# A change to a kernel

A Trainium2 kernel in raw Bass. Each change is traced through the code before it is run; then its result is given, and at the end why.

## The inputs

From the reference program:

~~~python
kernel_name = 'mk_adaln_d1_jaxref_r8_0dc757'
~~~

The reference program's inputs, by name, type and shape:

~~~text
L0_attn_x: float32 [8, 512, 256]
L0_attn_w_in: float32 [1280, 256]
L0_attn_w_out: float32 [256, 256]
L0_ffn_w_gate_up: float32 [2048, 256]
L0_ffn_w_proj: float32 [256, 1024]
L0_c: float32 [8, 256]
L0_wmod: float32 [256, 1536]
~~~

## The kernel

This version passes the check below. Parts that the changes do not touch are left out, as marked.

~~~python
import numpy as np
import concourse.bass as bass
from concourse import mybir
from contextlib import ExitStack
def adaln_attention_ffn_kernel(nc, x, w_in, w_out, w_gate_up, w_proj, c, wmod, gate_rows, out):
    fp32, fp16, bf16, i32 = mybir.dt.float32, mybir.dt.float16, mybir.dt.bfloat16, mybir.dt.int32
    ALU, ACT, AX = mybir.AluOpType, mybir.ActivationFunctionType, mybir.AxisListType
    P = 128
    B, S, D = x.shape
    HID = w_gate_up.shape[0] // 2
    NT = S // P
    NC = D // P
    NM = w_in.shape[0] // P
    NH = HID // P
    HEADS, CHUNK, GROUP = 16, 64, 64
# ... lines 16 to 30 left out
    with ctx:
        def sb(name, shape, dt=fp32):
            return ctx.enter_context(nc.sbuf_tensor(name, shape, dt))
        def sem(name):
            return ctx.enter_context(nc.semaphore(name))
        x_all = sb("x_all", [P, B, NT, D])
        ident = sb("ident", [P, P])
        ident16 = sb("ident16", [P, P], bf16)
# ... lines 39 to 42 left out
        win_hi = sb("win_hi", [P, NC, NM * P], fp16)
        win_lo = sb("win_lo", [P, NC, NM * P], fp16)
# ... lines 45 to 49 left out
        cols_p = sb("cols_p", [P, B, NM])
# ... lines 51 to 55 left out
        WU, WP = 2 * HID // P * D, D // P * HID
        WUNIT = 2 * S
# ... lines 58 to 64 left out
        row_peak = sb("row_peak", [P, NM])
        row_bits = sb("row_bits", [P, NM], i32)
        row_scale = sb("row_scale", [P, NM], i32)
        row_unscale = sb("row_unscale", [P, NM], i32)
        row_out = sb("row_out", [P, NM])
# ... lines 70 to 75 left out
        w_peak = sb("w_peak", [P, 1])
# ... lines 77 to 88 left out
        h2 = ffn_in[:, 1].rearrange("p (c s) -> p c s", s=S)
        h2_hi = ffn_in[:, 2, 0:S].bitcast(fp16).rearrange("p (c s) -> p c s", s=S)
        h2_lo = ffn_in[:, 2, S:2 * S].bitcast(fp16).rearrange("p (c s) -> p c s", s=S)
        now_h1 = sb("now_h1", [P, 2 * NC])
        now_p = sb("now_p", [P, NM])
# ... lines 94 to 106 left out
        QH = P // HD
# ... lines 108 to 126 left out
        def unit_raw(u, k):
            n = UNITS[u]
            at = n * WUNIT + k * S if n < 4 else WU + k * HID + (n - 4) * S
            return wraw[:, at:at + S].bitcast(bf16)
        def unit_space(at):
            return hidden_all[:, at // (6 * S), at % (6 * S):at % (6 * S) + S].bitcast(bf16)
        w_bf = [unit_space(at * S) for at in (0, 1, 2, 3, 8, 9)]
        wmag = [unit_raw(u, 0) for u in range(4)] + [unit_space(at * S) for at in (10, 11)]
        wscale = [unit_raw(u, 1) for u in range(6)]
        def unit_target(u, k):
# ... lines 137 to 139 left out
            first = 4 * (n - 4) + 2 * k
            return wprojT[:, first:first + 2, :].rearrange("p t d -> p (t d)")
        wmod_sb = ffn_in[:, :, :].rearrange("p a b -> p (a b)").rearrange("p (n m) -> p n m", m=6 * D)
        win = recur[:, :, :].rearrange("p a b -> p (a b)")[:, 0:NM * D].rearrange("p (m d) -> p m d", d=D)
# ... lines 144 to 147 left out
        ring = [ctx.enter_context(nc.psum_tensor(f"ring{n}", [P, S], fp32)) for n in range(4)]
        turn = [ctx.enter_context(nc.psum_tensor(f"turn{n}", [P, S], fp32)) for n in range(NC)]
        rows = [ctx.enter_context(nc.psum_tensor(f"rows{n}", [P, S], fp32)) for n in range(2)]
# ... lines 151 to 166 left out
        wraw_ps, wbf_ok, wmag_ok = sem("wraw_ps"), sem("wbf_ok"), sem("wmag_ok")
        wmean_ps, wscale_ok = sem("wmean_ps"), sem("wscale_ok")
        tern_ok, wsum_ps, wT_ok = sem("tern_ok"), sem("wsum_ps"), sem("wT_ok")
        scales_ps, nowf_first = sem("scales_ps"), sem("nowf_first")
        wpk_ok, wpk_ps = sem("wpk_ok"), sem("wpk_ps")
# ... lines 172 to 174 left out
        h1_act, h1_ok, h2_act, h2_ok = sem("h1_act"), sem("h1_ok"), sem("h2_act"), sem("h2_ok")
        proj_ps, proj_read = sem("proj_ps"), sem("proj_read")
# ... lines 177 to 179 left out
        qsum_ps, qms_ok, seed_ok, newton, qrs_ok, qrs_ps, q_scaled = (
            sem("qsum_ps"), sem("qms_ok"), sem("seed_ok"), sem("newton"), sem("qrs_ok"), sem("qrs_ps"), sem("q_scaled"))
        qwide_ok = sem("qwide_ok")
        y_ok, wo_ps, x1_ok, wga_ok = sem("y_ok"), sem("wo_ps"), sem("x1_ok"), sem("wga_ok")
        gate_ps, up_ps, silu_ok, hid_ok = sem("gate_ps"), sem("up_ps"), sem("silu_ok"), sem("hid_ok")
        hi_ok, lo_ok = sem("hi_ok"), sem("lo_ok")
        h2_last = sem("h2_last")
        gram_ps, hms_ok, hrs_ok = sem("gram_ps"), sem("hms_ok"), sem("hrs_ok")
        down_ps, f_scaled, out_ok, last_out = sem("down_ps"), sem("f_scaled"), sem("out_ok"), sem("last_out")
        WIN_ORDER = (A, K, V, G, Q)
        win_bank = ring[0:4] + rows[0:1]
        mod_bank = (rows[0], rows[1], rows[1])
        last_bank = rows[0:2] + ring[2:4]
        STEPS = 4
        LAST_TILES = ((0, 2), (2, 1), (3, 1))
        T2_AT = 6
        QSUM_AT = 0
        XN_AT, XN_TILES = 7, 2
        GATE_AT = (1, 2, 4)
        WIDEN_AT = 6
# ... lines 200 to 206 stand in the diff
            def load_wmod(n):
                sp.dma_start(wmod_sb[:, :, n * S:(n + 1) * S],
                             wmod[:, n * S:(n + 1) * S].rearrange("(n p) m -> p n m", p=P)).then_inc(wmod_in[n], 16)
            sp.dma_start(c_sb[:, :], c).then_inc(c_in, 16)
            sp.dma_start(win[:, :, :], w_in.rearrange("(n p) m -> p n m", p=P)).then_inc(win_in, 16)
            load_wmod(0)
            sp.dma_start(x_all[:, 0], x[0].rearrange("(n p) m -> p n m", p=P)).then_inc(x_in[0], 16)
            load_wmod(1)
            load_wmod(2)
            sp.dma_start(wraw[:, 0:WU].rearrange("p (n m) -> p n m", m=D),
                         w_gate_up.rearrange("(n p) m -> p n m", p=P)).then_inc(wu_in, 16)
            sp.dma_start(x_all[:, 1], x[1].rearrange("(n p) m -> p n m", p=P)).then_inc(x_in[1], 16)
            sp.dma_start(wraw[:, WU:].rearrange("p (n m) -> p n m", m=HID),
                         w_proj.rearrange("(n p) m -> p n m", p=P)).then_inc(wp_in, 16)
            sp.dma_start(wout[:, :, :], w_out.rearrange("(n p) m -> p n m", p=P)).then_inc(wout_in, 16)
            for b in range(2, B):
                sp.dma_start(x_all[:, b], x[b].rearrange("(n p) m -> p n m", p=P)).then_inc(x_in[b], 16)
            for n in range(2):
                sp.wait_ge(gc_ok, n + 1)
                sp.dma_start(gate_rows[n], gclamp[:, n]).then_inc(gates_stored, 16)
# ... lines 227 to 234 left out
            for n, (first, count) in enumerate(LAST_TILES):
                at = slice(first, first + count)
                sp.wait_ge(last_out, n + 1)
                sp.dma_start(x_rows[B - 1][:, at], x_all[:, B - 1, at]).then_inc(stored, 16)
# ... lines 239 to 252 left out
        def _(pool):
# ... lines 254 to 262 left out
            pool.affine_select(out=ident[:, :], in_=ones[:, :], compare_op=ALU.is_equal, fill=0.0, base=0,
# ... lines 264 to 271 left out
            for g in range(P // GROUP):
                at = slice(g * GROUP, (g + 1) * GROUP)
                pool.wait_ge(blocks_ok, g + 1)
                pool.memset(block_mean[at, at], 0.5 / GROUP).then_inc(blocks_ok, 1)
# ... lines 276 to 280 left out
            def query_norm(b):
# ... lines 282 to 284 left out
                for k in range(3):
                    at = n0 + 1 + k * STEPS
                    pool.wait_ge(newton, at)
                    pool.tensor_tensor(nt_a[:, :], q_rs[:, :], q_rs[:, :], ALU.mult).then_inc(newton, 1)
                    pool.wait_ge(newton, at + 1)
                    pool.tensor_tensor(nt_b[:, :], nt_a[:, :], q_nms[:, :], ALU.mult).then_inc(newton, 1)
                    pool.wait_ge(newton, at + 2)
                    pool.tensor_tensor(nt_a[:, :], nt_b[:, :], newton_add[:, :].to_broadcast([P, QN]), ALU.add).then_inc(newton, 1)
                    pool.wait_ge(newton, at + 3)
# ... lines 294 to 340 left out
        def _(act):
            act.wait_ge(c_in, 16)
            act.activation(c_act[:, :], c_sb[:, :], ACT.Silu).then_inc(c_silu, 1)
            act.wait_ge(row_scales, 1)
            for kind in WIN_ORDER:
                m = 2 * kind + 1
                act.activation(win[:, m, :], win[:, m, :], ACT.Copy,
                               scale=row_scale[:, m:m + 1].bitcast(fp32)).then_inc(win_scaled[1], 1)
            def mod_rows(n):
                act.wait_ge(mod_ps, n + 1)
                act.activation(mod[:, 2 * n:2 * n + 2, :].rearrange("b k d -> b (k d)"), mod_bank[n][0:B, :],
                               ACT.Copy).then_inc(mod_ok, 1)
            def win_high(j):
                kind = WIN_ORDER[j]
                act.wait_ge(win_ps, j + 1)
                act.activation(win_hi[:, :, 2 * kind * P:2 * (kind + 1) * P].rearrange("p c (m k) -> p m c k", k=P),
                               win_bank[j][:, :].rearrange("p (m c k) -> p m c k", c=NC, k=P),
                               ACT.Copy).then_inc(winhi_ok, 1)
            def round_unit(u, banks):
# ... lines 360 to 365 stand in the diff
                act.wait_ge(wmean_ps, u + 1)
                for k in range(2):
                    ins = act.activation(wscale[u][:, k * S:(k + 1) * S], banks[k][:, :], ACT.Copy)
                ins.then_inc(wscale_ok, 1)
            def store_unit(u):
                act.wait_ge(wsum_ps, u + 1)
                for k in range(2):
                    ins = act.activation(unit_target(u, k), TARGET_BANKS[u][k][:, :], ACT.Copy)
                ins.then_inc(wT_ok, 1)
            def modulate_half(h, hh, hh_hi, now, done):
                act.activation(hh[:, h], turn[h][:, :], ACT.Identity, bias=now[:, NC + h:NC + h + 1],
                               scale=now[:, h:h + 1]).then_inc(done, 1)
                act.activation(hh_hi[:, h], turn[h][:, :], ACT.Identity, bias=now[:, NC + h:NC + h + 1],
                               scale=now[:, h:h + 1]).then_inc(done, 1)
            def take(now, table, b, done):
                act.activation(now[:, :], row_of(table, b), ACT.Copy).then_inc(done, 1)
            def modulate1(b):
                if not isinstance(b, int) or b > 0:
                    take(now_h1, cols_h1, b, nowh_ok)
# ... lines 385 to 388 left out
            def evacuate(b, n):
                m = ORDER[n]
                kind, h = m // NC, m % NC
                act.wait_ge(proj_ps, b * NM + n + 1)
                src, scale = ring[n % 4][:, :], now_p[:, m:m + 1]
                if kind == A:
                    ins = act.activation(decay[:, h], src, ACT.Tanh, bias=one_col[:, 0:1], scale=scale)
                elif kind == K:
                    ins = act.activation(kv[:, h], src, ACT.Tanh, scale=scale)
                elif kind == V:
                    ins = act.activation(v_t[:, h], src, ACT.Copy, scale=scale)
                elif kind == G:
                    ins = act.activation(gate[:, h], src, ACT.Tanh, scale=scale)
                else:
                    act.activation(q_sq[:, h], src, ACT.Square, scale=scale)
                    ins = act.activation(q_t[:, h], src, ACT.Copy, scale=scale)
                ins.then_inc(proj_read, 1)
# ... lines 406 to 408 left out
            def projections(b, f):
                take_projection_scales(b)
                for n in range(NM):
                    evacuate(b, n)
                    if T2_AT - 1 <= n < T2_AT - 1 + NC:
                        if n == T2_AT - 1:
                            act.wait_ge(nowf_ok, f + 1)
                            act.wait_ge(t2_ps, f + 1)
                        modulate_half(n - T2_AT + 1, h2, h2_hi, now_f, h2_act)
            def query_ms(b):
                act.wait_ge(qsum_ps, b + 1)
                act.activation(q_nms[:, :], rows[0][:, 0:QN], ACT.Identity, bias=one_col[:, 2:3], scale=-0.5 / HD)
                act.activation(q_ms[:, :], rows[0][:, 0:QN], ACT.Identity, bias=one_col[:, 1:2],
                               scale=1.0 / HD).then_inc(qms_ok, 1)
            def query_widen(b):
                act.wait_ge(qrs_ok, b + 1)
                act.activation(q_rs_wide[:, :].rearrange("p (q e) -> p q e", e=HD),
                               q_rs[:, :].unsqueeze(2).to_broadcast([P, QN, HD]), ACT.Copy).then_inc(qwide_ok, 1)
            def silu(f, m):
                act.wait_ge(gate_ps, f * NH + m + 1)
                act.activation(silu_g[:, m % 2], ring[2 * ((m + 1) % 2)][:, :], ACT.Silu,
                               scale=now_f[:, 2 * NC:2 * NC + 1]).then_inc(silu_ok, 1)
            def high(f, m):
                act.wait_ge(hid_ok, f * NH + m + 1)
                act.activation(hid_hl[:, m, :, 0], hid[:, m].rearrange("p (t c) -> p t c", c=P),
                               ACT.Copy).then_inc(hi_ok, 1)
# ... lines 435 to 442 stand in the diff
                        high(f, m - 1)
                    if m == QSUM_AT and b is not None:
                        query_ms(b)
                    if m == WIDEN_AT and b is not None:
                        query_widen(b)
                high(f, NH - 1)
                if following is not None:
                    modulate1(following)
                if not isinstance(f, int) or f < B - 1:
                    act.wait_ge(hid_ok, (f + 1) * NH)
                    act.wait_ge(hms_ok, f + 1)
                    take(now_f, cols_f, f + 1, nowf_ok)
            mod_rows(0)
            for j in range(5):
                win_high(j)
            act.wait_ge(cols_ok, 1)
            modulate1(0)
            mod_rows(1)
            act.wait_ge(cols_ok, 2)
            take_projection_scales(0)
            for n in range(NM):
# ... lines 464 to 481 stand in the diff
                evacuate(1, n)
            scale_unit(3, rows)
# ... lines 484 to 507 stand in the diff
            ffn(0, 1, 2, first=True)
            with act.Fori(2, B - 1) as i:
                projections(i, i - 1)
                ffn(i - 1, i, i + 1)
            projections(B - 1, B - 2)
            ffn(B - 2, B - 1)
            act.wait_ge(nowf_ok, B)
            act.wait_ge(t2_ps, B)
            modulate_half(0, h2, h2_hi, now_f, h2_act)
            ffn(B - 1)
        @block.vector
        def _(dve):
            own = [0]
            def link(ins):
                own[0] += 1
                ins.then_inc(v_setup, 1)
                dve.wait_ge(v_setup, own[0])
            def exp_to_scale(dst, bits, k):
                link(nc.vector.tensor_scalar(dst, bits, -1.0, (k + 254) * EXP1, ALU.mult, ALU.add))
            def modulation_peaks(n):
                k_c, k_s = (CA, CB)[n], (SA, SB)[n]
                link(dve.tensor_scalar(mod[:, k_c], mod[:, k_c], 1.0, None, ALU.add))
                dve.tensor_reduce(peak[:, 2 * n:2 * n + 1], mod[:, k_c], AX.X, ALU.max, apply_absolute_value=True)
                link(dve.tensor_reduce(peak[:, 2 * n + 1:2 * n + 2], mod[:, k_s], AX.X, ALU.max,
                                       apply_absolute_value=True))
                dve.tensor_tensor(peak_diag[:, 2 * n:2 * n + 2], ident[0:B, 0:B].unsqueeze(1).to_broadcast([B, 2, B]),
                                  peak[:, 2 * n:2 * n + 2].unsqueeze(2).to_broadcast([B, 2, B]),
                                  ALU.mult).then_inc(peak_ok, 1)
            def modulation_powers(n):
                dve.wait_ge(peaks_ps, n + 1)
                link(dve.tensor_copy(modT[:, 4 * n:4 * n + 4, :].rearrange("p k b -> p (k b)"), rows[1][:, 0:4 * B]))
                link(dve.tensor_copy(peaks[:, 2 * n:2 * n + 2, :].rearrange("p k b -> p (k b)"),
                                     rows[1][:, 4 * B:6 * B]))
# ... lines 541 to 548 left out
            dve.tensor_copy(ident16[:, :], ident[:, :])
            for k in range(2):
                dve.tensor_scalar(pick[:, k], ident[:, :], (1.0 + k) / HID, None, ALU.mult)
            dve.wait_ge(cT_ps, 1)
            dve.tensor_copy(cT[:, :, :].rearrange("p n b -> p (n b)"), turn[0][:, 0:NC * B]).then_inc(cT_ok, 1)
            dve.wait_ge(win_in, 16)
            link(dve.tensor_reduce(row_peak[:, :], win[:, :, :], AX.X, ALU.max, apply_absolute_value=True))
# ... lines 556 to 566 left out
            def ln_combine(k, b, tiles=range(NT)):
# ... lines 568 to 574 left out
                at = slice(tiles[0], tiles[-1] + 1)
                dve.tensor_scalar(var_eps[:, k, at], meanvar[:, k, at, 1], LN_EPS, None,
# ... lines 577 to 588 left out
            def low_parts(n, hh, hh_hi, hh_lo, act_done, done, halves=range(NC)):
                for h in halves:
                    dve.wait_ge(act_done, (n * NC + h + 1) * 2)
                    dve.tensor_tensor(hh_lo[:, h], hh[:, h], hh_hi[:, h], ALU.subtract).then_inc(done, 1)
            def recurrence_prefix(b, halves=range(NC)):
                for h in halves:
                    dve.wait_ge(proj_read, b * NM + h + 1)
# ... lines 596 to 603 left out
            def key_value(b):
                for h in range(NC):
                    dve.wait_ge(proj_read, b * NM + 5 + h)
# ... lines 607 to 623 left out
            def gate_memory(b, h):
                if h == 0:
                    dve.wait_ge(proj_read, b * NM + 8)
# ... lines 627 to 635 left out
            def query_scale(b):
                dve.wait_ge(proj_read, b * NM + NM)
                for h in range(NC):
                    dve.wait_ge(qrs_ps, b * NC + h + 1)
                    dve.tensor_tensor(q_t[:, h], turn[h][:, :], q_t[:, h], ALU.mult).then_inc(q_scaled, 1)
# ... lines 641 to 653 left out
            def first_residual(b, halves=range(2)):
                for n in halves:
                    dve.wait_ge(wo_ps, b * 2 + n + 1)
                    xs = x_of(b)[:, 2 * n:2 * n + 2]
                    dve.tensor_tensor(xs, xs, ring[2 + n][:, :].rearrange("p (t d) -> p t d", d=D),
                                      ALU.add).then_inc(x1_ok, 1)
            def second_ln(b):
                dve.wait_ge(x1_ok, 2 * b + 2)
                dve.memset(tick[0:1, 0:1], 0.0)
                ln_statistics(1, b)
            def hidden(f, m):
                dve.wait_ge(silu_ok, f * NH + m + 1)
                dve.wait_ge(up_ps, f * NH + m + 1)
                dve.scalar_tensor_tensor(hid[:, m], ring[2 * ((m + 1) % 2) + 1][:, :],
# ... lines 668 to 673 left out
            def hidden_squares(f, tiles=range(NT)):
                for t in tiles:
                    if t % 2 == 0:
                        dve.wait_ge(gram_ps, f * 2 + t // 2 + 1)
                    gram = ring[t // 2][:, (t % 2) * 2 * P:(t % 2 + 1) * 2 * P]
# ... lines 679 to 689 left out
            def scale_ffn(f):
                dve.wait_ge(hrs_ok, f + 1)
                for t in range(NT):
                    if t % 2 == 0:
                        dve.wait_ge(down_ps, f * NT + t + 2)
                    scale_tile(f, t, rows[t // 2][:, (t % 2) * D:(t % 2 + 1) * D])
# ... lines 696 to 703 left out
            link(dve.tensor_scalar(row_out[:, A * NC:(G + 1) * NC], row_unscale[:, A * NC:(G + 1) * NC].bitcast(fp32),
                                   0.5, None, ALU.mult))
            normalise(0, 0, xn1)
            modulation_powers(0)
            for h in range(NC):
                dve.tensor_tensor(cols_h1[:, :, h], modT[:, 2 + h], s1, ALU.mult)
                link(dve.tensor_tensor(cols_h1[:, :, NC + h], modT[:, h], s1, ALU.mult))
            dve.tensor_copy(now_h1[:, :], cols_h1[:, 0]).then_inc(cols_ok, 1)
            dve.tensor_tensor(cols_p[:, :, :], row_out[:, :].unsqueeze(1).to_broadcast([P, B, NM]),
                              u1.unsqueeze(2).to_broadcast([P, B, NM]), ALU.mult).then_inc(cols_ok, 1)
            def win_low(j):
                kind = WIN_ORDER[j]
                at = slice(2 * kind * P, 2 * (kind + 1) * P)
                dve.wait_ge(winhi_ok, j + 1)
                dve.tensor_tensor(win_lo[:, :, at].rearrange("p c (m k) -> p m c k", k=P),
                                  win_bank[j][:, :].rearrange("p (m c k) -> p m c k", c=NC, k=P),
                                  win_hi[:, :, at].rearrange("p c (m k) -> p m c k", k=P),
                                  ALU.subtract).then_inc(winlo_ok, 1)
            for j in range(3):
                win_low(j)
# ... lines 724 to 734 stand in the diff
                dve.tensor_tensor(mag, mag, w, ALU.subtract).then_inc(tern_ok, 1)
            def ffn_tiles(f, b=None, following=None, first=False):
                for m in range(NH):
                    hidden(f, m)
                    if m == 0 and b is not None:
                        query_seed(b)
                        gate_memory(b, 0)
                    if m in GATE_AT and b is not None:
                        n = 1 + GATE_AT.index(m)
                        if n == 2:
                            gate_memory(b, 1)
                        else:
                            gate_value(n // 2)
                    if m == GW_AT and b is not None:
                        gate_weights(b)
# ... lines 750 to 755 stand in the diff
                    if following is not None and m == XN_AT:
                        normalise(0, following, xn1, range(XN_TILES))
                low(f, NH - 1)
                if following is not None:
                    normalise(0, following, xn1, range(XN_TILES, NT))
            def step(b, f, last=False):
                if not last:
                    first_ln(b + 1)
                first_residual(f)
                second_ln(f)
                normalise(1, f, xn2)
                recurrence_prefix(b)
                low_parts(f, h2, h2_hi, h2_lo, h2_act, h2_ok)
                recurrence(b)
                ffn_tiles(f, b, None if last else b + 1)
                query_scale(b)
                combine(b)
                if not last:
                    hidden_squares(f)
                    low_parts(b + 1, h1, h1_hi, h1_lo, h1_act, h1_ok)
                    scale_ffn(f)
            def scale_peak():
                dve.wait_ge(wpk_ps, 1)
                dve.tensor_reduce(w_peak1[:, :], ring[1][0:1, 128:256], AX.X, ALU.max).then_inc(wpk_ok, 1)
            def hidden_powers():
                dve.wait_ge(wpk_ps, 2)
                dve.tensor_copy(w_peak_all[:, :], ring[1][:, 256:257]).then_inc(wpk_ok, 1)
                dve.wait_ge(wpk_ok, 3)
                link(dve.tensor_tensor(bound[:, 2], peaks[:, 2], peaks[:, 3], ALU.add))
                link(dve.tensor_scalar(bound[:, 2], bound[:, 2], w_peak_all[:, 0:1], N_LN * N_LN * TERN_MAX, ALU.mult, ALU.mult))
                link(dve.tensor_scalar(bound[:, 2], bound[:, 2], 2.0 ** -14, None, ALU.max))
                link(dve.tensor_scalar(bound_bits[:, 2], bound[:, 2].bitcast(i32), EXP_MASK, None, ALU.bitwise_and))
                exp_to_scale(pow2[:, 2], bound_bits[:, 2], 6)
                sG = pow2[:, 2].bitcast(fp32)
                link(dve.tensor_tensor(hid_scale[:, :], sG, sG, ALU.mult))
                link(dve.tensor_tensor(hid_scale2[:, :], hid_scale[:, :], hid_scale[:, :], ALU.mult))
                dve.tensor_copy(cols_f[:, :, 2 * NC], u2)
                dve.tensor_tensor(cols_f[:, :, 2 * NC + 1], u2, hid_scale[:, :], ALU.mult)
# ... lines 794 to 800 stand in the diff
            recurrence(0)
# ... lines 802 to 813 stand in the diff
                dve.tensor_tensor(cols_f[:, :, h], modT[:, 6 + h], s2, ALU.mult)
                dve.tensor_tensor(cols_f[:, :, NC + h], modT[:, 4 + h], s2, ALU.mult).then_inc(cols_ok, 1)
            query_scale(0)
            dve.wait_ge(gates_in[0], 16)
# ... lines 818 to 835 stand in the diff
                dve.wait_ge(x_in[b], 16)
            ffn_tiles(0, 1, 2, first=True)
            query_scale(1)
            combine(1)
            hidden_squares(0)
            low_parts(2, h1, h1_hi, h1_lo, h1_act, h1_ok)
            dve.wait_ge(gates_in[1], 16)
            scale_ffn(0)
            with dve.Fori(2, B - 1) as i:
                step(i, i - 1)
            step(B - 1, B - 2, last=True)
            f = B - 1
            for n in range(2):
                tiles = range(2 * n, 2 * n + 2)
                first_residual(f, (n,))
                dve.wait_ge(x1_ok, 2 * f + n + 1)
                for t in tiles:
                    ln_tile(1, f, t)
                ln_combine(1, f, tiles)
# ... lines 855 to 860 left out
            for dst in (h2, h2_hi):
                dve.tensor_scalar(dst[:, 1], turn[1][:, :], now_f[:, 1:2], now_f[:, NC + 1:NC + 2],
                                  ALU.mult, ALU.add).then_inc(h2_last, 1)
            low_parts(f, h2, h2_hi, h2_lo, h2_act, h2_ok, range(1))
            dve.wait_ge(h2_last, 2)
            dve.tensor_tensor(h2_lo[:, 1], h2[:, 1], h2_hi[:, 1], ALU.subtract).then_inc(h2_ok, 1)
# ... lines 867 to 870 left out
            for first, count in LAST_TILES:
                for t in range(first, first + count):
                    dve.wait_ge(down_ps, f * NT + t + 1)
                    scale_tile(f, t, last_bank[t][:, 0:D])
                dve.wait_ge(f_scaled, f * NT + first + count)
                xs = x_all[:, f, first:first + count]
                dve.tensor_tensor(xs, xs, ffn_g[:, first:first + count], ALU.add).then_inc(last_out, 1)
        @block.tensor
        def _(pe):
            pe.wait_ge(ident_ok, 1)
            pe.wait_ge(c_silu, 1)
            for h in range(NC):
                mm = pe.transpose(turn[0][:, h * B:(h + 1) * B], c_act[:, h * P:(h + 1) * P], ident[0:B, 0:B])
            mm.then_inc(cT_ps, 1)
            pe.wait_ge(cT_ok, 1)
            def modulation(n):
                pe.wait_ge(wmod_in[n], 16)
                for h in range(NC):
                    mm = pe.matmul(mod_bank[n][0:B, :], cT[:, h, :], wmod_sb[:, h, n * S:(n + 1) * S],
                                   start=(h == 0), stop=(h == NC - 1))
                mm.then_inc(mod_ps, 1)
            def turn_win(j):
                for which in range(2):
                    pe.wait_ge(win_scaled[which], j + 1)
                for k in range(4):
                    m, h = 2 * WIN_ORDER[j] + k // 2, k % 2
                    mm = pe.transpose(win_bank[j][:, k * P:(k + 1) * P], win[:, m, h * P:(h + 1) * P], ident[:, :])
                mm.then_inc(win_ps, 1)
            def turn_modulation(n):
                pe.wait_ge(peak_ok, n + 1)
                for i, k in enumerate(((SA, CA), (SB, CB))[n]):
                    for h in range(NC):
                        at = (2 * i + h) * B
                        pe.transpose(rows[1][:, at:at + B], mod[:, k, h * P:(h + 1) * P], ident[0:B, 0:B])
                pe.matmul(rows[1][:, 4 * B:6 * B], ones[0:B, :],
                          peak_diag[:, 2 * n:2 * n + 2, :].rearrange("b k c -> b (k c)"),
                          start=True, stop=True).then_inc(peaks_ps, 1)
            def turn_tokens(src, done, tiles=range(NT)):
                for h in range(NC):
                    for t in tiles:
                        mm = pe.transpose(turn[h][:, t * P:(t + 1) * P], src[:, t, h * P:(h + 1) * P], ident[:, :])
                if tiles[-1] == NT - 1:
                    mm.then_inc(done, 1)
# ... lines 914 to 919 left out
            def project_tile(b, n):
                m, k = ORDER[n], 0
                for h in range(NC):
                    if n == 0:
                        pe.wait_ge(h1_ok, b * NC + h + 1)
                    w_hi, w_lo = win_hi[:, h, m * P:(m + 1) * P], win_lo[:, h, m * P:(m + 1) * P]
                    for w, r in ((w_hi, h1_hi), (w_hi, h1_lo), (w_lo, h1_hi)):
                        mm = pe.matmul(ring[n % 4][:, :], w, r[:, h, :], start=(k == 0), stop=(k == 5))
                        k += 1
                mm.then_inc(proj_ps, 1)
            def project(b, f):
                pe.wait_ge(hms_ok, b - 1)
                for n in range(NM):
                    if n == T2_AT:
                        ln_turn2(f)
                    if n >= 4:
                        pe.wait_ge(proj_read, b * NM + n - 3)
                    elif n >= 2:
                        pe.wait_ge(x1_ok, f * 2 + n - 1)
                    project_tile(b, n)
            def query_sums(b):
                pe.wait_ge(proj_read, b * NM + NM)
                for j in range(NT):
                    for h in range(NC):
                        at = (j * NC + h) * QH
                        mm = pe.matmul(rows[0][:, at:at + QH], q_sq[:, h, j * P:(j + 1) * P], head_sum[:, :],
                                       start=True, stop=True)
                mm.then_inc(qsum_ps, 1)
            def query_spread(b):
                pe.wait_ge(qwide_ok, b + 1)
                for h in range(NC):
                    for j in range(NT):
                        at = (j * NC + h) * P
                        mm = pe.transpose(turn[h][:, j * P:(j + 1) * P], q_rs_wide[:, at:at + P], ident[:, :])
                    mm.then_inc(qrs_ps, 1)
            def output_projection(b):
                for t in range(NT):
                    for h in range(NC):
                        if t == 0:
                            pe.wait_ge(y_ok, b * NC + h + 1)
                            if h == 0:
                                pe.wait_ge(wga_ok, b + 1)
                        mm = pe.matmul(ring[2 + t // 2][:, (t % 2) * D:(t % 2 + 1) * D], q_t[:, h, t * P:(t + 1) * P],
                                       wout_ga[:, h, :], start=(h == 0), stop=(h == NC - 1))
                    if t % 2:
                        mm.then_inc(wo_ps, 1)
            def gate_up(f, m, b=None):
                if m < 2 and b is not None:
                    pe.wait_ge(proj_read, b * NM + 8 + 2 * m)
# ... lines 969 to 971 left out
                for which, done in ((0, gate_ps), (1, up_ps)):
                    k, at = 0, (which * NH + m) * P
                    for h in range(NC):
                        if m == 0 and which == 0:
                            pe.wait_ge(h2_ok, f * NC + h + 1)
                        for r in (h2_hi, h2_lo):
                            mm = pe.matmul(ring[2 * ((m + 1) % 2) + which][:, :], wguT[:, h, at:at + P], r[:, h, :],
                                           start=(k == 0), stop=(k == 3))
                            k += 1
                    mm.then_inc(done, 1)
            def square_sums(n):
                for t in (2 * n, 2 * n + 1):
                    for m in range(NH):
                        mm = pe.matmul(ring[n][:, (t % 2) * 2 * P:(t % 2 + 1) * 2 * P], hid_hl[:, m, t, 0],
                                       hid_hl[:, m, t].rearrange("p k c -> p (k c)"),
                                       start=(m == 0), stop=(m == NH - 1))
                mm.then_inc(gram_ps, 1)
            def down_part(f, t, m, dst):
                for part in range(2):
                    mm = pe.matmul(dst, hid_hl[:, m, t, part], wprojT[:, m, :],
                                   start=(m == 0 and part == 0), stop=(m == NH - 1 and part == 1))
                if m == NH - 1:
                    mm.then_inc(down_ps, 1)
            def down(f, tiles, parts=range(NH)):
                for t in tiles:
                    for m in parts:
# ... lines 998 to 1000 left out
                        down_part(f, t, m, rows[t // 2][:, (t % 2) * D:(t % 2 + 1) * D])
            def turn_unit(u, banks):
                n = UNITS[u]
                pe.wait_ge(wu_in if n < 4 else wp_in, 16)
                for k in range(2):
                    for j in range(4):
                        if n < 4:
                            at = n * WUNIT + j * D + k * P
                        else:
                            at = WU + (j % 2) * HID + (4 * (n - 4) + 2 * k + j // 2) * P
                        mm = pe.transpose(banks[k][:, j * P:(j + 1) * P], wraw[:, at:at + P], ident[:, :])
                mm.then_inc(wraw_ps, 1)
            def mean_unit(u, banks):
                pe.wait_ge(wmag_ok, u + 1)
                for k in range(2):
                    mm = pe.matmul(banks[k][:, :], block_mean[:, :], wmag[u][:, k * S:(k + 1) * S], start=True, stop=True)
                mm.then_inc(wmean_ps, 1)
            def sum_unit(u):
                pe.wait_ge(tern_ok, u + 1)
                for k in range(2):
                    bank, at = TARGET_BANKS[u][k], slice(k * S, (k + 1) * S)
                    pe.matmul(bank[:, :], ident16[:, :], w_bf[u][:, at], start=True, stop=False)
                    mm = pe.matmul(bank[:, :], ident16[:, :], wmag[u][:, at], start=False, stop=True)
                mm.then_inc(wsum_ps, 1)
            def gather_scales():
                pe.wait_ge(tern_ok, 4)
# ... lines 1027 to 1033 stand in the diff
                query_spread(b)
                down(f, (0, 1))
                pe.wait_ge(q_scaled, b * NC + NC)
                ln_turn1(b + 1)
                square_sums(0)
                square_sums(1)
                down(f, (2, 3))
            modulation(0)
            for j in range(2):
                turn_win(j)
            turn_modulation(0)
            for j in range(2, 4):
                turn_win(j)
            pe.wait_ge(mod_ok, 1)
            turn_win(4)
            ln_turn1(0)
            pe.wait_ge(cols_ok, 1)
            modulation(1)
            pe.wait_ge(sel_ok, 2)
            pe.wait_ge(blocks_ok, 3)
            pe.wait_ge(mod_ok, 2)
            for n in range(NM):
                if n < 4 or n == 8:
                    pe.wait_ge(winlo_ok, 5 if n == 8 else n + 1)
                if n >= 4:
                    pe.wait_ge(proj_read, n - 3)
                project_tile(0, n)
                if n == 2:
                    pe.wait_ge(winlo_ok, 5)
                    turn_unit(0, rows)
                elif n == 5:
                    pe.wait_ge(wbf_ok, 2)
                    turn_unit(1, rows)
            pe.wait_ge(proj_read, 8)
            mean_unit(0, ring[2:4])
            mean_unit(1, turn)
            pe.wait_ge(wbf_ok, 4)
            query_sums(0)
            pe.wait_ge(wscale_ok, 2)
            ln_turn1(1)
            turn_unit(2, ring[0:2])
            modulation(2)
            pe.wait_ge(wout_in, 16)
            for h in range(NC):
                for m in range(NC):
                    mm = pe.transpose(ring[2][:, h * D + m * P:h * D + (m + 1) * P], wout[:, m, h * P:(h + 1) * P],
                                      ident[:, :])
            mm.then_inc(wout_ps, 1)
            pe.wait_ge(qms_ok, 1)
            pe.wait_ge(mod_ok, 3)
            mean_unit(2, rows)
            pe.wait_ge(h1_act, 2 * NC * 2)
            turn_unit(3, turn)
            pe.wait_ge(wbf_ok, 6)
            for n in range(2):
                project_tile(1, n)
            pe.wait_ge(wscale_ok, 3)
            turn_modulation(1)
            pe.wait_ge(woutT_ok, 1)
            project_tile(1, 2)
            pe.wait_ge(wbf_ok, 8)
            query_spread(0)
            project_tile(1, 3)
            pe.wait_ge(cols_ok, 2 + NC)
            mean_unit(3, rows)
# ... lines 1099 to 1138 stand in the diff
                    else:
                        pe.wait_ge(wT_ok, 5)
                    sum_unit(4 + SUM_AT.index(m))
            pe.wait_ge(wT_ok, 6)
            ffn_out(0, 1)
            output_projection(1)
            def attend_and_expand(b):
                project(b, b - 1)
                for m in range(NH):
                    gate_up(b - 1, m, b)
                    if m == QSUM_AT:
                        query_sums(b)
            with pe.Fori(2, B - 1) as i:
                attend_and_expand(i)
                ffn_out(i - 1, i)
                output_projection(i)
            attend_and_expand(B - 1)
            query_spread(B - 1)
            down(B - 2, (0, 1))
            output_projection(B - 1)
# ... lines 1159 to 1202 left out
~~~

## The check

Each version is built for the chip and then run in the instruction-level simulator with its race detector on. The run must end, and the outputs must be finite and agree with the reference within bounds. A version can fail by a data race, a semaphore race, a deadlock, NaN or inf, wrong values, a read of memory that it has not written, or a refusal by the build. The simulator fills memory that was never written with NaN and refuses most reads of bytes that still belong to an earlier tile.

## Change 1, to the kernel above

~~~diff
--- before.py
+++ after.py
@@ -200,7 +200,7 @@
         GW_AT = 6
         LN_AT = 2
         TERN_AT, SUM_AT = (1, 3), (3, 5)
-        TARGET_BANKS = (rows, rows, turn, turn, rows, rows)
+        TARGET_BANKS = (rows, turn, rows, turn, rows, rows)
         block = ctx.enter_context(nc.Block())
         @block.sync
         def _(sp):
@@ -360,6 +360,7 @@
                 act.wait_ge(wraw_ps, u + 1)
                 for k in range(2):
                     act.activation(w_bf[u][:, k * S:(k + 1) * S], banks[k][:, :], ACT.Copy).then_inc(wbf_ok, 1)
+            def magnitude(u):
                 act.wait_ge(wbf_ok, 2 * u + 2)
                 act.activation(wmag[u], w_bf[u], ACT.Abs, scale=2.0).then_inc(wmag_ok, 1)
             def scale_unit(u, banks):
@@ -435,8 +436,8 @@
             def ffn(f, b=None, following=None, first=False):
                 for m in range(NH):
                     silu(f, m)
-                    if first and m == 0:
-                        scale_unit(5, turn)
+                    if first and m < 2:
+                        scale_unit(4 + m, turn)
                     if first and m in SUM_AT:
                         store_unit(4 + SUM_AT.index(m))
                     if m >= 1:
@@ -464,18 +465,22 @@
                 evacuate(0, n)
                 if n == 3:
                     round_unit(0, rows)
+                    magnitude(0)
                 elif n == 6:
                     round_unit(1, rows)
+                    magnitude(1)
             scale_unit(0, ring[2:4])
             scale_unit(1, turn)
             query_ms(0)
             modulate1(1)
             mod_rows(2)
             round_unit(2, ring[0:2])
+            magnitude(2)
             scale_unit(2, rows)
             act.wait_ge(wout_ps, 1)
             act.activation(woutT[:, :, :].rearrange("p c m -> p (c m)"), ring[2][:, :], ACT.Copy, scale=0.5).then_inc(woutT_ok, 1)
             round_unit(3, turn)
+            magnitude(3)
             take_projection_scales(1)
             query_widen(0)
             for n in range(4):
@@ -484,24 +489,24 @@
             for n in range(4, 6):
                 evacuate(1, n)
             store_unit(0)
-            for n in range(6, 8):
+            store_unit(1)
+            for n in range(6, 9):
                 evacuate(1, n)
-            store_unit(1)
             store_unit(2)
-            for n in range(8, NM):
-                evacuate(1, n)
+            evacuate(1, 9)
+            store_unit(3)
             act.wait_ge(gc_ok, 2)
             act.wait_ge(peaks_ps, 2)
             round_unit(4, rows)
-            store_unit(3)
             act.wait_ge(cols_ok, 2 + NC)
             act.activation(now_f[:, 0:2 * NC], cols_f[:, 0, 0:2 * NC], ACT.Copy).then_inc(nowf_first, 1)
             act.wait_ge(nowf_first, 1)
             act.wait_ge(t2_ps, 1)
             for h in range(NC):
                 modulate_half(h, h2, h2_hi, now_f, h2_act)
-            scale_unit(4, rows)
-            round_unit(5, rows)
+            round_unit(5, ring[2:4])
+            magnitude(4)
+            magnitude(5)
             act.wait_ge(cols_ok, 2 + NC + 1)
             act.activation(now_f[:, 2 * NC:], cols_f[:, 0, 2 * NC:], ACT.Copy).then_inc(nowf_ok, 1)
             act.wait_ge(nowf_ok, 1)
@@ -724,11 +729,13 @@
             low_parts(0, h1, h1_hi, h1_lo, h1_act, h1_ok)
             for j in range(3, 5):
                 win_low(j)
-            def ternary(u):
-                w, mag, scl = w_bf[u], wmag[u], wscale[u]
+            def compare(u):
+                mag, scl = wmag[u], wscale[u]
                 dve.wait_ge(wscale_ok, u + 1)
                 link(dve.tensor_scalar(scl, scl, SCALE_MIN, None, ALU.max))
                 link(dve.tensor_tensor(mag, mag, scl, ALU.is_gt))
+            def ternary(u):
+                w, mag, scl = w_bf[u], wmag[u], wscale[u]
                 link(dve.tensor_tensor(mag, mag, scl, ALU.mult))
                 link(dve.scalar_tensor_tensor(mag.bitcast(i32), w.bitcast(i32), SIGNS, mag.bitcast(i32),
                                               ALU.bitwise_and, ALU.bitwise_or))
@@ -750,6 +757,7 @@
                     if first and m == LN_AT:
                         first_ln(following)
                     if first and m in TERN_AT:
+                        compare(4 + TERN_AT.index(m))
                         ternary(4 + TERN_AT.index(m))
                     if m >= 1:
                         low(f, m - 1)
@@ -794,7 +802,7 @@
                 dve.tensor_scalar(cols_f[:, :, 2 * NC + 2], hid_scale2[:, :], RMS_EPS, None, ALU.mult).then_inc(cols_ok, 1)
             def peak_of_scales():
                 dve.wait_ge(scales_ps, 1)
-                dve.tensor_reduce(w_peak[:, :], ring[0][:, 0:64], AX.X, ALU.max).then_inc(wpk_ok, 1)
+                dve.tensor_reduce(w_peak[:, :], ring[1][:, 0:64], AX.X, ALU.max).then_inc(wpk_ok, 1)
             recurrence_prefix(0)
             dve.wait_ge(x_in[1], 16)
             first_ln(1)
@@ -802,12 +810,15 @@
             for h in range(NC):
                 gate_half(0, h)
             normalise(0, 1, xn1)
+            compare(0)
             query_seed(0)
             ternary(0)
+            compare(1)
             ternary(1)
             low_parts(1, h1, h1_hi, h1_lo, h1_act, h1_ok)
             dve.wait_ge(mod_ok, 3)
             modulation_peaks(1)
+            compare(2)
             ternary(2)
             modulation_powers(1)
             for h in range(NC):
@@ -818,18 +829,18 @@
             dve.wait_ge(woutT_ok, 1)
             gate_weights(0)
             combine(0)
+            compare(3)
             ternary(3)
             first_residual(0)
             second_ln(0)
+            peak_of_scales()
             recurrence_prefix(1, range(1))
             normalise(1, 0, xn2)
-            peak_of_scales()
             recurrence_prefix(1, range(1, NC))
             scale_peak()
-            low_parts(0, h2, h2_hi, h2_lo, h2_act, h2_ok, range(1))
             key_value(1)
-            low_parts(0, h2, h2_hi, h2_lo, h2_act, h2_ok, range(1, NC))
             hidden_powers()
+            low_parts(0, h2, h2_hi, h2_lo, h2_act, h2_ok)
             for h in range(NC):
                 memory_scan(1, h)
             for b in range(2, B):
@@ -1027,7 +1038,7 @@
                 for u in range(4):
                     for j in range(8):
                         at = (u * 8 + j) * 2
-                        mm = pe.matmul(ring[0][:, at:at + 2], wscale[u][:, j * P:(j + 1) * P], ident16[:, 0:P:GROUP],
+                        mm = pe.matmul(ring[1][:, at:at + 2], wscale[u][:, j * P:(j + 1) * P], ident16[:, 0:P:GROUP],
                                        start=True, stop=True)
                 mm.then_inc(scales_ps, 1)
             def ffn_out(f, b):
@@ -1099,40 +1110,45 @@
             for n in range(4, 6):
                 pe.wait_ge(proj_read, NM + n - 3)
                 project_tile(1, n)
+            pe.wait_ge(proj_read, NM + 4)
+            output_projection(0)
             pe.wait_ge(wscale_ok, 4)
             sum_unit(0)
+            sum_unit(1)
             for n in range(6, 8):
                 pe.wait_ge(proj_read, NM + n - 3)
+                pe.wait_ge(x1_ok, n - 5)
                 project_tile(1, n)
+            pe.wait_ge(proj_read, NM + 6)
+            gather_scales()
+            project_tile(1, 8)
             pe.wait_ge(wT_ok, 1)
-            sum_unit(1)
+            sum_unit(2)
+            pe.wait_ge(wpk_ok, 1)
+            project_tile(1, 9)
+            pe.wait_ge(wT_ok, 2)
+            sum_unit(3)
+            pe.wait_ge(wT_ok, 3)
+            turn_unit(4, rows)
             pe.wait_ge(proj_read, NM + 8)
-            output_projection(0)
-            sum_unit(2)
-            for n in range(8, NM):
-                project_tile(1, n)
-            pe.wait_ge(wT_ok, 2)
-            turn_unit(4, rows)
-            pe.wait_ge(wT_ok, 3)
-            sum_unit(3)
+            turn_unit(5, ring[2:4])
             pe.wait_ge(proj_read, NM + NM)
-            gather_scales()
+            pe.transpose(ring[1][0:1, 128:256], w_peak[:, :], ident[:, :]).then_inc(wpk_ps, 1)
             pe.wait_ge(wT_ok, 4)
             ln_turn2(0)
-            pe.wait_ge(wpk_ok, 1)
-            pe.transpose(ring[1][0:1, 128:256], w_peak[:, :], ident[:, :]).then_inc(wpk_ps, 1)
-            mean_unit(4, rows)
-            pe.wait_ge(wscale_ok, 5)
-            turn_unit(5, rows)
             pe.wait_ge(wpk_ok, 2)
             pe.matmul(ring[1][:, 256:257], ones[0:1, :], w_peak1[:, :], start=True, stop=True).then_inc(wpk_ps, 1)
+            pe.wait_ge(wbf_ok, 12)
             for m in range(NH):
                 if m == 1:
                     pe.wait_ge(wpk_ok, 3)
                 gate_up(0, m, 1)
                 if m == 0:
+                    mean_unit(4, turn)
+                    query_sums(1)
+                elif m == 1:
+                    pe.wait_ge(wscale_ok, 5)
                     mean_unit(5, turn)
-                    query_sums(1)
                 elif m in SUM_AT:
                     if m == SUM_AT[0]:
                         pe.wait_ge(qms_ok, 2)
~~~

### Trace

1. The hunks, in order.
 - `TARGET_BANKS`: units 0 to 3 become rows, turn, rows, turn; units 4 and 5 stay on rows.
 - ACT: `round_unit` loses its Abs tail, now `magnitude(u)` (wbf_ok, wmag_ok).
 - ACT `ffn`: `scale_unit(4, turn)` at m=0 and `scale_unit(5, turn)` at m=1.
 - ACT setup: `magnitude` calls added, stores reordered, `scale_unit(4, rows)` dropped, `round_unit(5, ring[2:4])`.
 - DVE: `ternary` split into `compare` and `ternary`; calls placed anew; the scale peak is read from ring[1]; `peak_of_scales` and `low_parts(0, h2…)` move.
 - PE: `gather_scales` writes ring[1]; the run from project tiles 4, 5 to the first gate_up loop is reordered; mean units 4 and 5 both use turn.

2. `magnitude(u)` waits `wbf_ok >= 2u+2`. Units 0 to 3 call it straight after `round_unit`, as before. For units 4 and 5 both rounds come first: wbf_ok reaches 10, then 12, then the waits for 10 and 12. Can another increment satisfy the wait for 10 early? All wbf_ok increments come from ACT, and the Trainium skill (PSUM) states that the ScalarE queue is strict FIFO; unit 4's copies are increments 9 and 10. Abs stays bf16 SBUF to SBUF. Closed.

3. `compare(u)` waits `wscale_ok >= u+1`, then links the max and the is_gt; `ternary(u)` starts with the product of mag and scl. Each link waits on v_setup. The calls run compare(0), query_seed(0), ternary(0), compare(1), ternary(1), compare(2), ternary(2), compare(3), ternary(3), and for 4 and 5 the pair at m=1 and m=3. Each ternary has its compare before it. The names w, mag and scl are bound in both functions. Moving compare(0) ahead of query_seed(0) asks for wscale_ok 1, which ACT gives before query_ms(0). No cycle.

4. PE after tiles 4 and 5 of batch 1: `proj_read >= NM+4`, so the evacuations of n=2, 3 (ring[2], ring[3]) are done. `output_projection(0)` then writes ring[2] and ring[3]. It needs y_ok and wga_ok, from DVE combine(0) and gate_weights(0), which stand before compare(3); of their inputs, woutT_ok and query_spread(0) come from earlier ACT and PE work, and gates_in[0] from a DMA of the sync engine. Then n=6 waits x1_ok 1 and n=7 waits x1_ok 2, so DVE has read ring[2] and ring[3] before they are overwritten. x1_ok comes from first_residual(0), behind ternary(3), which needs wscale_ok 4 from `scale_unit(3, rows)`; mean_unit(3, rows) was issued earlier. It progresses.

5. Banks of the sums. sum_unit(0) writes rows after wscale_ok 4, so scale_unit(3) has read them. sum_unit(1) writes turn: its last contents are query_spread(0), read by query_scale(0), and PE has passed y_ok from the later combine. sum_unit(2) writes rows after wT_ok 1 (store 0). sum_unit(3) writes turn after wT_ok 2 (store 1). turn_unit(4, rows) follows wT_ok 3, and ln_turn2(0) into turn follows wT_ok 4. Every overwrite has its reader's increment in front.

6. Does ACT's order match? ACT runs evacuate 4, 5; store 0; store 1; evacuate 6, 7, 8; store 2; evacuate 9; store 3. PE gives wsum_ps 1 and 2 before tile 6, then tiles 6, 7, gather, tile 8, sum 2, tile 9, sum 3. Tile 8 has no wait of its own on ring[0], but NM+6 already covers NM+5. wT_ok 1 and 2 fall before evacuate 6; wT_ok 3 is store 2, before evacuate 9, and needs only wsum_ps 3. No circular wait.

7. ring[1] for the scales. Tile 5 sits there; its evacuation is proj_read NM+6, waited on before `gather_scales()`. gather also waits tern_ok 4, so compare(3)'s clamp of wscale[3] is done. Columns written: u=3, j=7 gives at=62, so 0:64, as read. `peak_of_scales` waits scales_ps 1 and gives wpk_ok 1; tile 9 (ring[1]) waits for it. DVE now blocks here before recurrence_prefix(1) and normalise(1, 0). Does PE need either before gather? Tiles 6 and 7 need proj_read and x1_ok 1, 2 only. No.

8. The peak transpose writes ring[1][0:1, 128:256] after `proj_read >= 20`, so evacuate(1, 9) has drained tile 9; w_peak was covered by the earlier wpk_ok 1. scale_peak gives wpk_ok 2, the matmul to column 256 follows, hidden_powers gives wpk_ok 3, and gate_up m=1, which uses ring[0] and ring[1], waits 3. Row 0 has been read before the matmul touches the bank.

9. DVE now puts key_value(1) and hidden_powers() before all of low_parts(0, h2). hidden_powers needs wpk_ps 2, which PE issues after ln_turn2(0); that needs xn2 (normalise earlier) and wT_ok 4, not h2_ok. Closed.

10. Unit 5: `turn_unit(5, ring[2:4])` waits NM+8, so tiles 6 and 7 are evacuated. ACT copies it after modulate_half; that needs t2_ps 1, which does not depend on unit 5's wbf_ok increments. PE waits `wbf_ok >= 12` before gate_up(0, 0, 1), whose banks at m=0 are ring[2] and ring[3]. It also covers round_unit(4)'s read of rows before query_sums(1) writes rows[0].

11. mean_unit(4, turn) at m=0 waits wmag_ok 5. Is turn still being read by modulate_half? gate_up(0, 0) has waited h2_ok 1 and 2, and low_parts raises those after h2_act 2 and 4, so both halves are read. scale_unit(4, turn) gives wscale_ok 5; PE waits it at m=1 before mean_unit(5, turn). ACT runs silu(0), scale 4, query_ms, silu(1), scale 5; PE runs gate_up 0, mean 4, query_sums, gate_up 1, mean 5. They agree. DVE compare(4) at m=1 needs wscale_ok 5, available by then.

12. At m=3 sum_unit(4) into rows waits qms_ok 2 and tern_ok 5; at m=5 sum_unit(5) waits wT_ok 5 and tern_ok 6. query_spread(1) later overwrites turn after tern_ok 6, which implies scale_unit(5) has read it.

13. SBUF aliases. w_bf and wmag 4, 5 lie in hidden_all, whose hid_hl layout is left out. Their last readers are still ternary at m=1, 3 and the sums at m=3, 5; the later mean and scale of unit 4 end before ternary(4), so no lifetime grows. wscale[4] overwrites raw unit 4 only after wmean_ps 5, long after its transposes. store_unit(1) comes somewhat earlier; unit_target's first branch is left out. Batch 1's q_t evacuation (tiles 8, 9) stays behind output_projection(0) on PE, which reads batch 0's q_t.

14. Weighing: no printed access is left unordered and no wait lacks an increment that can arrive. The riskiest new access is project_tile(1, 9) over ring[1] while DVE reduces the scales there; `pe.wait_ge(wpk_ok, 1)` closes it. The values computed are the same. The forecast is a pass, with remaining doubt in the left-out aliases.

Verdict before the run: it passes the check (chance of passing: 86 in 100).

### Result

The version passed the check. It also gave the right result on a Trainium2 chip.

## Why change 1 passed

A near version failed with a data race:

~~~text
PsumBankConflict: PSUM bank conflict (core 0): PE WRITE(ring2) and the earlier Activation READ(ring2) both use PSUM bank 2, partitions 0-31, and nothing orders them: the earlier instruction is Activation instruction #62 and engine PE is only synchronized with Activation instructions through #61.
Prior Instruction I-440 : ACT Activation wait:S[proj_ps]>=13 out=[dt.float32@kv_set:[[1024, 128], [1, 512]]] in=[dt.float32@ring2_set:[[512, 128], [1, 512]], 0, dt.float32@now_p_set+2:[[10, 128], [1, 1]], 0] func=ActivationFunctionType.Tanh  update:S[proj_read]++1
[cut]
~~~

From that version to this one:

~~~diff
--- before.py
+++ after.py
@@ -1111,4 +1111,5 @@
                 pe.wait_ge(proj_read, NM + n - 3)
                 project_tile(1, n)
+            pe.wait_ge(proj_read, NM + 4)
             output_projection(0)
             pe.wait_ge(wscale_ok, 4)
~~~

The tightest place is `output_projection(0)`, moved up to stand right after batch 1's tiles 4 and 5. It writes `ring[2]` and `ring[3]`, which still hold batch 1's tiles 2 and 3 until ACT evacuates them. The loop above waits only `proj_read >= NM + n - 3`, which is 11 and 12, so it covers evacuations 0 and 1. The waits inside `output_projection`, on `y_ok` and `wga_ok`, speak of DVE work on batch 0 and say nothing of these two reads. The added `pe.wait_ge(proj_read, NM + 4)`, value 14, covers evacuations 2 and 3.

The near version lacks only that line. Its message shows the Activation read with `S[proj_ps]>=13`, which is `NM + 2 + 1`: evacuation 2, a Tanh into `kv` from `ring2`. PE is ordered with Activation only through #61, and this read is #62. The PE write is likely the first matmul of `output_projection(0)`; the message does not name it. By the same count the read of `ring[3]` would be equally uncovered; the message shows only `ring2`.

The rule that two engines on one PSUM bank and quadrant need an order is in the message and in the Trainium skill's PSUM page.

The trace in hindsight. The forecast was right. Step 4 decided it: it read `proj_read >= NM+4` as the drain of `ring[2]` and `ring[3]`, and the near version's conflict is on `ring2` without that wait. Step 14 ranked tile 9 over `ring[1]` as the riskiest new access; the run without `wpk_ok` 1 there is not run. One detail of step 3 is false: `compare` binds only `mag` and `scl`, and `w` is bound in `ternary` alone. It does no harm, since `compare` does not use `w`. Step 13 rested on left-out lines, the `hid_hl` layout in `hidden_all` and `unit_target`'s first branch; the simulator pass and the right result on the chip answer those doubts for these inputs.

To carry over. When a matmul group is moved earlier into PSUM banks shared with a rotating set of tiles, compute for each bank the semaphore value of its last reader and check that the writing engine has waited for that value, since the rotation's own waits may lag by several tiles.
